# A change to a kernel

A Trainium2 kernel in raw Bass. Each change is traced through the code before it is run; then its result is given, and at the end why.

## The inputs

From the reference program:

~~~python
kernel_name = 'mk_seq_postln_d1_jaxref_r8_66d5f3'
~~~

The reference program's inputs, by name, type and shape:

~~~text
L0_attn_x: float32 [2, 2048, 128]
L0_attn_ln_gamma: float32 [128]
L0_attn_ln_beta: float32 [128]
L0_attn_in_proj_w: float32 [512, 128]
L0_attn_conv_w: float32 [256, 1, 4]
L0_attn_conv_b: float32 [256]
L0_attn_x_proj_w: float32 [96, 256]
L0_attn_dt_proj_w: float32 [256, 64]
L0_attn_dt_proj_b: float32 [256]
L0_attn_A_log: float32 [256, 16]
L0_attn_D: float32 [256]
L0_attn_out_proj_w: float32 [128, 256]
L0_ffn_Wg: float32 [128, 8]
L0_ffn_bg: float32 [8]
L0_ffn_W1: float32 [8, 128, 512]
L0_ffn_b1: float32 [8, 512]
L0_ffn_W2: float32 [8, 512, 128]
L0_ffn_b2: float32 [8, 128]
~~~

## The kernel

This version passes the check below. Parts that the changes do not touch are left out, as marked.

~~~python
from contextlib import ExitStack
import concourse.bass as bass
from concourse import mybir
ALU = mybir.AluOpType
ACT = mybir.ActivationFunctionType
BF16 = mybir.dt.bfloat16
F32 = mybir.dt.float32
U32 = mybir.dt.uint32
AX_X = mybir.AxisListType.X
P = 128
B, L, D = 2, 2048, 128
DI, N, RANK, TAPS = 256, 16, 64, 4
E, H = 8, 512
T = 512
UNITS = B * L // T
TT = T // P
HALVES = DI // P
CH = P // N
QUADS = 8
STEPS = 4 * QUADS
HK = H // P
XP = RANK + 2 * N
NTOK = B * L
MAXT = 2 * NTOK // P + E - 1
ROOM = NTOK // P
REGION = ROOM + 1
ROWS = 2 * NTOK + 2 * E * P
WIDE = 132
K_PARTS = {"base": E, "thresholds": ROOM, "numbers": MAXT, "lane": E, "one8": E, "idc": TT, "spare": 2 * E, "fold": 4 * 32}
K_AT = {}
CONSTS = 0
# ... lines 32 to 34 left out
FILLS = ("T", "u0", "u1", "z0", "z1", "x", "c", "dt0", "dt1")
FIRST_FILLS = ("T", "u0", "u1", "x", "dt0", "dt1", "c", "z0", "z1")
def fill_of(u, what):
    return 9 * u + (FILLS if u else FIRST_FILLS).index(what)
def mamba_moe(nc, consts, bcsel, du_d, xs, results, x, ln_gamma, ln_beta, in_proj_w, conv_w, conv_b, x_proj_w,
              dt_proj_w, dt_proj_b, A_log, Dskip, out_proj_w, Wg, bg, W1, b1, W2, b2, out):
    with ExitStack() as ctx:
        def sb(name, shape, dt=F32):
            return ctx.enter_context(nc.sbuf_tensor(name, shape, dt))
        def sem(name):
            return ctx.enter_context(nc.semaphore(name))
        def after(eng, semaphore, value):
            if value > 0:
                eng.wait_ge(semaphore, value)
# ... lines 49 to 72 left out
        def const(name):
            return kc[:, K_AT[name][0]:K_AT[name][1]]
# ... lines 75 to 101 left out
        flow = [sb(f"flow{r}", [P, 4, T]) for r in range(3)]
# ... lines 103 to 112 left out
        alog_nc = scratch[0:32, 2304:2432]
        b1_raw = scratch[0:32, 2432:2560]
        yg = sb("yg", [P, HALVES, T])
        res = sb("res", [P, TT, D])
        cst = sb("cst", [P, TT, 6])
        cmv = sb("cmv", [P, TT, 2])
        cveps = sb("cveps", [P, TT])
        crstd = sb("crstd", [P, TT])
        cnmean = sb("cnmean", [P, TT])
        cnmr = sb("cnmr", [P, TT])
        xn = [sb(f"xn{b}", [P, TT, WIDE]) for b in range(B)]
        xnT = sb("xnT", [P, T])
        lg = sb("lg", [P, TT, E])
        top = sb("top", [P, TT, 8])
        topi = sb("topi", [P, TT, 8], U32)
        topf = sb("topf", [P, 2, TT])
        oh = sb("oh", [P, 2, TT, E])
        taken = sb("taken", [P, TT, E], BF16)
        ex = sb("ex", [P, TT, E])
        esum = sb("esum", [P, TT])
        erec = sb("erec", [P, TT])
        rank = sb("rank", [P, TT, E])
        masked = sb("masked", [P, 2, TT, E])
        run = sb("run", [P, E])
        posf = sb("posf", [P, 2 * TT])
# ... lines 138 to 177 left out
        bank = [ctx.enter_context(nc.psum_tensor(f"bank{i}", [P, 512], F32)) for i in range(8)]
        dbank, Brep, ybank, fbank, mbank = bank[0:3], bank[3], bank[4], bank[5:7], bank[7]
# ... lines 180 to 209 left out
        s_du = sem("du_done")
        s_duw = [sem(f"du_written{b}") for b in range(2)]
        s_hi = sem("hi_part")
        s_r1 = sem("rest_done")
        s_mid = sem("mid_part")
        s_lo = sem("lo_part")
        s_dst = [sem(f"delta_parts_stacked{b}") for b in range(B)]
        s_br = sem("B_replicated")
        s_dul = [sem(f"du_spread{r}") for r in range(3)]
        s_dr = sem("delta_spread")
        s_ex = sem("decay_done")
        s_bu = sem("inflow_done")
        s_sc = sem("scan_done")
        s_st = sem("state_kept")
        s_hc = sem("hc_done")
        s_y = sem("y_added")
        s_yd = sem("y_gated")
        s_mf = sem("m_bank_filled")
        s_md = sem("m_bank_drained")
        s_cst = sem("ln1_stats")
        s_cag = sem("ln1_aggr")
        s_crs = sem("ln1_rstd")
        s_xn = sem("xn_done")
        s_top = sem("top_found")
        s_ti = sem("top_indexed")
# ... lines 235 to 259 left out
        e_pr = sem("row_probability")
        e_id = sem("destination_index")
        e_yp = sem("output_weighed")
        e_sc = [sem(f"results_scattered{r}") for r in range(8)]
        c_in = [sem(f"results_loaded{r}") for r in range(4)]
        c_1 = sem("pair_added")
        s_fs2 = sem("ln2_stats")
        s_fa2 = sem("ln2_aggr")
        s_fe2 = sem("ln2_eps_and_mean")
        s_fr2 = sem("ln2_rstd")
        s_fin = sem("final_done")
        s_out = [sem(f"out_stored{r}") for r in range(4)]
        def tile_of(q, j):
            return 16 * (q // 4) + 4 * j + q % 4
        block = ctx.enter_context(nc.Block())
        @block.sync
        def _(sp):
            def load_x(u):
                after(sp, s_md, 4 * (u - 4) + 1 if u >= 4 else 0)
                sp.dma_start(xin[u % 4][:], x[u % 2, bass.ds(u // 2 * T, T), :].rearrange("(t p) d -> p t d", p=P))\
                    .then_inc(s_x[u % 4], 16)
            def spread_du(Q):
                u, q = Q // QUADS, Q % QUADS
                sp.wait_ge(s_duw[u % 2], 64 * (u // 2 + 1))
                after(sp, s_sc, 4 * Q - 8)
                sp.dma_start(flow[Q % 3][:].rearrange("p j t -> p (j t)"),
                             du_d[u % 2, q // 4, q % 4].unsqueeze(0).broadcast_to([N, CH, 4 * T]))\
                    .then_inc(s_dul[Q % 3], 16)
            def store_du(u):
                sp.wait_ge(s_du, u + 1)
                after(sp, s_bu, QUADS * (u - 1))
                for j in range(4):
                    sp.dma_start(du_d[u % 2].rearrange("h m c (j t) -> j (m c) h t", j=4)[j],
                                 du[32 * j:32 * j + 32, :, :]).then_inc(s_duw[u % 2], 16)
            def stack(u, p):
                sp.wait_ge((s_hi, s_mid, s_lo)[p], u + 1)
                after(sp, s_dr, STEPS * (u - 1))
                for j in range(4):
                    sp.dma_start(dparts[u % 2][32 * p:32 * p + 32, j:j + 5:4, :],
                                 part[p][32 * j:32 * j + 32, :, :]).then_inc(s_dst[u % 2], 16)
            load_x(0)
            few = nc.allow_non_contiguous_dma(reason="a few hundred elements")
            few.__enter__()
# ... lines 303 to 309 left out
            for dst, src in ((gam, ln_gamma), (bet, ln_beta)):
                sp.dma_start(dst[:], src.unsqueeze(1)).then_inc(s_w, 16)
            for dst, src in ((cb, conv_b), (dtb, dt_proj_b), (dsk, Dskip)):
                sp.dma_start(dst[:], src.rearrange("(h p) -> p h", p=P)).then_inc(s_w, 16)
# ... lines 314 to 330 left out
            def host(j):
                nxt = j + 1 < UNITS
                spread_du(QUADS * j + 3)
                spread_du(QUADS * j + 4)
                spread_du(QUADS * j + 5)
                if j >= 1 and j + 3 < UNITS:
                    load_x(j + 3)
                spread_du(QUADS * j + 6)
                if nxt:
                    stack(j + 1, 0)
                    store_du(j + 1)
                spread_du(QUADS * j + 7)
                if nxt:
                    stack(j + 1, 1)
                if nxt:
                    stack(j + 1, 2)
                    for q in (8, 9, 10):
                        spread_du(QUADS * j + q)
                if j == 2:
                    sp.dma_start(w2_sb[:], W2.rearrange("e (k p) d -> p e k d", p=P)).then_inc(s_w3, 16)
                    sp.dma_start(b2_rep[:], b2.rearrange("e d -> (e d)").partition_broadcast(P)).then_inc(s_w3, 16)
# ... lines 352 to 362 left out
            def load_w1(n):
                e = sp.value_load(etab[0:1, n:n + 1], min_val=0, max_val=E - 1)
                after(sp, e_h, n - 3)
                sp.dma_start(w1r[n % 4], W1.rearrange("e d h -> (e d) h")[bass.ds(e * P, P), :]).then_inc(e_w[n % 4], 16)
            def load_tile(n):
                r = sp.value_load(rtab[0:1, n:n + 1], min_val=0, max_val=E * REGION + E - 1)
                after(sp, e_xT, n - 7)
                after(sp, e_ob, n - 7)
                sp.dma_start(xg[:, n % 8, :], xs[bass.ds(r * P, P), :]).then_inc(e_g[n % 8], 16)
# ... lines 372 to 377 left out
            def load_sum(u):
                after(sp, c_1, u - 3)
                for k in range(2):
                    sp.dma_start(ycomb[:, u % 4, k], results[bass.ds(NTOK * k + T * u, T), :]
                                 .rearrange("(t p) d -> p t d", p=P)).then_inc(c_in[u % 4], 16)
            def store(u):
                sp.wait_ge(s_fin, u + 1)
                sp.dma_start(out[u % 2, bass.ds(u // 2 * T, T), :].rearrange("(t p) d -> p t d", p=P),
                             final[u % 4]).then_inc(s_out[u % 4], 16)
# ... lines 387 to 399 left out
        def _(pool):
            chain = [0]
            def link(ins):
                chain[0] += 1
                ins.then_inc(s_k, 1)
                pool.wait_ge(s_k, chain[0])
# ... lines 406 to 409 left out
            def rsqrt(ve, rs, nm, product, moments, eps, done, u):
                nc.gpsimd.tensor_scalar(ve[:], moments[:, :, 1], eps, None, ALU.add).then_inc(done, 1)
                nc.gpsimd.tensor_scalar(nm[:], moments[:, :, 0], -1.0, None, ALU.mult).then_inc(done, 1)
                pool.wait_ge(done, 4 * u + 2)
                nc.gpsimd.tensor_tensor(rs[:], ve[:], minus_half[:], ALU.pow).then_inc(done, 1)
                pool.wait_ge(done, 4 * u + 3)
                nc.gpsimd.tensor_tensor(product[:], nm[:], rs[:], ALU.mult).then_inc(done, 1)
            def front_rstd(u):
                pool.wait_ge(s_fag, u + 1)
                after(pool, s_xh, u)
                rsqrt(veps, rstd, nmean, nmr, mv, 1e-6, s_frs, u)
            def back_rstd(u):
                pool.wait_ge(s_cag, u + 1)
                after(pool, s_xn, u)
                rsqrt(cveps, crstd, cnmean, cnmr, cmv, 1e-5, s_crs, u)
            def add_relu(u):
                pool.wait_ge(s_l1p, 3 * u + 3)
                nc.gpsimd.tensor_tensor(delta[:], delta[:], relu[:], ALU.add).then_inc(s_dl, 1)
            def rest_delta(u):
                pool.wait_ge(s_hi, u + 1)
                after(pool, s_mid, u)
                nc.gpsimd.tensor_tensor(rest[:], delta[:], part[0][:], ALU.subtract).then_inc(s_r1, 1)
            def low_delta(u):
                pool.wait_ge(s_mid, u + 1)
                after(pool, s_dst[(u - 1) % 2], 192 * ((u - 1) // 2 + 1) if u else 0)
                nc.gpsimd.tensor_tensor(part[2][:], rest[:], part[1][:], ALU.subtract).then_inc(s_lo, 1)
            def times_c(Q, pair):
                u, q = Q // QUADS, Q % QUADS
                pool.wait_ge(s_sc, 4 * Q + 2 * pair + 2)
                after(pool, s_y, Q - 1)
                if q == 0 and pair == 0:
                    pool.wait_ge(s_fd, fill_of(u, "c") + 1)
                if Q == 0 and pair == 0:
                    pool.wait_ge(s_fill, 16)
                two = slice(2 * pair, 2 * pair + 2)
                nc.gpsimd.tensor_tensor(hc[:, Q % 2, two, :], hs[:, Q % 2, two, :],
                                        Crep[u % 2][:].unsqueeze(1).broadcast_to([P, 2, T]), ALU.mult).then_inc(s_hc, 1)
            def shift_ex(u):
                pool.wait_ge(s_top, u + 1)
                nc.gpsimd.tensor_tensor(ex[:], top[:], top[:, :, 0:1].broadcast_to([P, TT, E]), ALU.subtract)\
                    .then_inc(s_exs, 1)
            def mask_ranks(u):
                pool.wait_ge(s_rk, u + 1)
                for k in range(2):
                    ins = nc.gpsimd.tensor_tensor(masked[:, k], oh[:, k], rank[:], ALU.mult)
                ins.then_inc(s_ma, 1)
            def places(u):
                pool.wait_ge(s_pf, u + 1)
                nc.gpsimd.tensor_copy(pos[u % 2][:], posf[:]).then_inc(s_po, 1)
            def tag_rows(u):
                pool.wait_ge(s_xn, u + 1)
                pool.wait_ge(s_er, u + 1)
                pool.wait_ge(s_ti, u + 1)
                row = xn[u % 2]
                nc.gpsimd.tensor_scalar(row[:, :, D], idc, float(T * u), None, ALU.add).then_inc(s_row, 1)
                nc.gpsimd.tensor_copy(row[:, :, D + 1], topi[:, :, 0]).then_inc(s_row, 1)
                nc.gpsimd.tensor_tensor(row[:, :, D + 2], ex[:, :, 0], erec[:], ALU.mult).then_inc(s_row, 1)
                nc.gpsimd.tensor_tensor(second[:], ex[:, :, 1], erec[:], ALU.mult).then_inc(s_row, 1)
                pool.wait_ge(s_row, 5 * u + 4)
                nc.gpsimd.tensor_tensor(row[:, :, D + 3], second[:], row[:, :, D + 2], ALU.subtract).then_inc(s_row, 1)
            def list_rows(u, n):
                if n == 0:
                    pool.wait_ge(s_po, u + 1)
                    pool.wait_ge(s_row, 5 * u + 5)
                    nc.gpsimd.tensor_tensor(carrier[:, u:u + 1], one8[:, 0:1], one8[:, 0:1], ALU.mult)
                nc.gpsimd.indirect_dma_start(
                    out=xs, out_offset=bass.IndirectOffsetOnAxis(ap=pos[u % 2][:, n:n + 1], axis=0),
                    in_=xn[u % 2][:, n % TT, :], in_offset=None).then_inc(s_scat[u % 2], 16)
            def host(j):
                late = j + 1 < UNITS
                add_at, rest_at, low_at = (6, 8, 10) if j else (8, 10, 12)
                for slot in range(2 * QUADS):
                    times_c(QUADS * j + slot // 2, slot % 2)
                    if j >= 1 and slot == 0 and j + 2 < UNITS:
                        front_rstd(j + 2)
                    if j == 0 and slot == 2:
                        front_rstd(2)
                    if j >= 2:
                        if slot == 1:
                            shift_ex(j - 2)
                        if slot == 2:
                            mask_ranks(j - 2)
                        if slot == 4:
                            places(j - 2)
                            tag_rows(j - 2)
                        if slot in (4, 5, 7, 11, 12, 13, 14, 15):
                            list_rows(j - 2, (4, 5, 7, 11, 12, 13, 14, 15).index(slot))
                    if slot == add_at and late:
                        add_relu(j + 1)
                    if slot == rest_at and late:
                        rest_delta(j + 1)
                    if slot == 9 and j >= 1:
                        back_rstd(j - 1)
                    if slot == low_at and late:
                        low_delta(j + 1)
# ... lines 505 to 522 left out
            nc.gpsimd.tensor_copy(fillb[:, :, D], spare[:, E:2 * E]).then_inc(s_idle, 1)
            nc.gpsimd.tensor_copy(fillb[:, :, D + 1], lane[:, E - 1:E].broadcast_to([P, E])).then_inc(s_idle, 1)
            add_relu(0)
            rest_delta(0)
# ... lines 527 to 545 left out
            def scatter(n):
                pool.wait_ge(e_id, n + 1)
                pool.wait_ge(e_ob, n + 1)
                nc.gpsimd.tensor_tensor(carrier[:, UNITS + n:UNITS + n + 1], one8[:, 0:1], one8[:, 0:1], ALU.mult)
                nc.gpsimd.indirect_dma_start(
                    out=results, out_offset=bass.IndirectOffsetOnAxis(ap=idn[:, n % 8:n % 8 + 1], axis=0),
                    in_=ybuf[:, n % 8, :], in_offset=None).then_inc(e_sc[n % 8], 16)
            for n in range(MAXT):
                scatter(n)
            for u in range(UNITS):
# ... lines 556 to 558 left out
                pool.wait_ge(s_fr2, 2 * u + 1)
                nc.gpsimd.tensor_tensor(fnmr[u % 4][:], fnmean[u % 4][:], frstd[u % 4][:], ALU.mult).then_inc(s_fr2, 1)
        @block.tensor
        def _(pe):
# ... lines 563 to 582 left out
            def front_bank(u, what):
                f = fill_of(u, what)
                after(pe, s_fd, f - 1)
                return fbank[f % 2]
            def drained(u, what):
                pe.wait_ge(s_fd, fill_of(u, what) + 1)
            def xhat_T(u):
                o = front_bank(u, "T")
                pe.wait_ge(s_xh, u + 1)
                for t in range(TT):
                    ins = nc.tensor.transpose(o[:, P * t:P * t + P], xhat[:, t, :], ident[:])
                ins.then_inc(s_ff, 1)
            def conv_u(u, h, taps):
                what = ("u0", "u1")[h]
                o = fbank[fill_of(u, what) % 2]
                if 0 in taps:
                    front_bank(u, what)
                    drained(u, "T")
                for k in taps:
                    ins = nc.tensor.matmul(o[:], wtapT[:, h, k, :], hT[u % 2][:, k:k + T],
                                           start=(k == 0), stop=(k == TAPS - 1))
                if TAPS - 1 in taps:
                    ins.then_inc(s_ff, 1)
            def proj_z(u, h):
                o = front_bank(u, ("z0", "z1")[h])
                nc.tensor.matmul(o[:], wzT[:, h, :], hT[u % 2][:, TAPS - 1:]).then_inc(s_ff, 1)
            def proj_x(u, hs_):
                o = fbank[fill_of(u, "x") % 2]
                if 0 in hs_:
                    front_bank(u, "x")
                    if u:
                        pe.wait_ge(s_silu, u + 1)
                    else:
                        pe.wait_ge(s_su, 1)
                for h in hs_:
                    ins = nc.tensor.matmul(o[0:XP, :], wxpT[:, h, :], uc[u % 3][:, h, :], start=(h == 0), stop=(h == 1))
                if 1 in hs_:
                    ins.then_inc(s_ff, 1)
            def spread_c(u):
                o = front_bank(u, "c")
                drained(u, "x")
                nc.tensor.matmul(o[:], bcs[RANK:XP, 1, :], xdbl[u % 2][RANK:XP, :]).then_inc(s_ff, 1)
            def proj_dt(u, h):
                o = front_bank(u, ("dt0", "dt1")[h])
                drained(u, "x")
                nc.tensor.matmul(o[:], wdtT[:, h, :], xdbl[u % 2][0:RANK, :]).then_inc(s_ff, 1)
            def spread_b(u):
                drained(u, "x")
                after(pe, s_bu, QUADS * u)
                nc.tensor.matmul(Brep[:], bcs[RANK:XP, 0, :], xdbl[u % 2][RANK:XP, :]).then_inc(s_br, 1)
            def spread_delta(G):
                u, g = G // STEPS, G % STEPS
                if g == 0:
                    pe.wait_ge(s_dst[u % 2], 192 * (u // 2 + 1))
                after(pe, s_sc, G - 2)
                nc.tensor.matmul(dbank[G % 3][:], sel[:, g // 4 % 4, :], dparts[u % 2][:, 4 * (g // 16) + g % 4, :])\
                    .then_inc(s_dr, 1)
            def add_states(Q):
                u, q = Q // QUADS, Q % QUADS
                pe.wait_ge(s_hc, 2 * Q + 2)
                if q % 4 == 0:
                    after(pe, s_yd, 2 * u + q // 4)
                for j in range(4):
                    ins = nc.tensor.matmul(ybank[32 * j:32 * j + 32, :], fold[:, q % 4, :], hc[:, Q % 2, j, :],
                                           start=(q % 4 == 0), stop=(q % 4 == 3))
                ins.then_inc(s_y, 1)
            def add_skip(u, h):
                nc.tensor.matmul(ybank[:], skip[:, h, :], uc[u % 3][:, h, :], start=False, stop=False)
            def out_proj(u, ts):
                if 0 in ts:
                    after(pe, s_md, 4 * u)
                    pe.wait_ge(s_yd, 2 * u + 2)
                for t in ts:
                    for h in range(HALVES):
                        ins = nc.tensor.matmul(mbank[:, P * t:P * t + P], yg[:, h, P * t:P * t + P], woutT[:, h, :],
                                               start=(h == 0), stop=(h == 1))
                if TT - 1 in ts:
                    ins.then_inc(s_mf, 1)
            def xn_T(u):
                pe.wait_ge(s_md, 4 * u + 1)
                pe.wait_ge(s_xn, u + 1)
                for t in range(TT):
                    ins = nc.tensor.transpose(mbank[:, P * t:P * t + P], xn[u % 2][:, t, 0:D], ident[:])
                ins.then_inc(s_mf, 1)
            def logits(u):
                pe.wait_ge(s_md, 4 * u + 2)
                for t in range(TT):
                    ins = nc.tensor.matmul(mbank[:, E * t:E * t + E], xnT[:, P * t:P * t + P], wg_sb[:])
                ins.then_inc(s_mf, 1)
            def ranks(u):
                pe.wait_ge(s_md, 4 * u + 3)
                pe.wait_ge(s_tk, u + 1)
                for t in range(TT + 1):
                    oo = mbank[:, E * t:E * t + E]
                    for s in range(t):
                        ins = nc.tensor.matmul(oo, ones[:], taken[:, s, :], start=(s == 0), stop=(t == TT and s == TT - 1))
                    if t < TT:
                        nc.tensor.matmul(oo, below[:], taken[:, t, :], start=(t == 0), stop=True)
                ins.then_inc(s_mf, 1)
            def host(j):
                late, early = j + 1 < UNITS, j + 2 < UNITS
                for g in range(STEPS):
                    spread_delta(STEPS * j + g)
                    if g >= 10 and g % 4 == 2:
                        add_states(QUADS * j + (g - 10) // 4)
                    if g in (2, 6) and j >= 1:
                        add_states(QUADS * j + (g - 10) // 4)
                    if g == 4 and j >= 2:
                        ranks(j - 2)
                    if j >= 1:
                        if g == 5:
                            add_skip(j - 1, 1)
                        if g == 13:
                            out_proj(j - 1, (0, 1))
                        if g == 15:
                            out_proj(j - 1, (2, 3))
                        if g == 25:
                            xn_T(j - 1)
                        if g == 29:
                            logits(j - 1)
                    if g == 19:
                        add_skip(j, 0)
                    if j == 0:
                        first_host(g)
                    else:
                        if late:
                            if g == 0:
                                spread_c(j + 1)
                            if g == 1:
                                proj_dt(j + 1, 0)
                            if g == 3:
                                proj_dt(j + 1, 1)
                        if early:
                            if g == 9:
                                xhat_T(j + 2)
                            if g == 11:
                                conv_u(j + 2, 0, (0, 1))
                            if g == 12:
                                conv_u(j + 2, 0, (2, 3))
                            if g == 16:
                                conv_u(j + 2, 1, (0, 1))
                            if g == 17:
                                conv_u(j + 2, 1, (2, 3))
                            if g == 20:
                                proj_z(j + 2, 0)
                            if g == 21:
                                proj_z(j + 2, 1)
                            if g == 27:
                                proj_x(j + 2, (0,))
                            if g == 28:
                                proj_x(j + 2, (1,))
                    if g == 31 and late:
                        spread_b(j + 1)
            def first_host(g):
                if g == 3:
                    proj_x(1, (0,))
                if g == 4:
                    proj_x(1, (1,))
                if g == 7:
                    spread_c(1)
                if g == 8:
                    proj_dt(1, 0)
                if g == 9:
                    proj_dt(1, 1)
                if g == 16:
                    xhat_T(2)
                if g == 18:
                    conv_u(2, 0, (0, 1))
                if g == 19:
                    conv_u(2, 0, (2, 3))
                if g == 21:
                    conv_u(2, 1, (0, 1))
                if g == 23:
                    conv_u(2, 1, (2, 3))
                if g == 24:
                    proj_z(2, 0)
                if g == 25:
                    proj_z(2, 1)
                if g == 29:
                    proj_x(2, (0,))
                if g == 30:
                    proj_x(2, (1,))
# ... lines 765 to 791 left out
            def x_T(n):
                pe.wait_ge(e_g[n % 8], 16 * (n // 8 + 1))
                after(pe, e_xe, n - 1)
                nc.tensor.transpose(xT_bank[n % 2][:, 0:P], xg[:, n % 8, 0:D], ident[:]).then_inc(e_xT, 1)
            def hidden(n):
                pe.wait_ge(e_xe, n + 1)
                pe.wait_ge(e_w[n % 4], 16 * (n // 4 + 1))
                after(pe, e_ge, n - 1)
                for k in range(HK):
                    ins = nc.tensor.matmul(h_bank[n % 2][:, P * k:P * k + P], w1r[n % 4][:, P * k:P * k + P],
                                           xTs[:, n % 2, :])
                ins.then_inc(e_h, 1)
            def output(n, e):
                pe.wait_ge(e_ge, n + 1)
                after(pe, e_ob, n - 1)
                for k in range(HK):
                    ins = nc.tensor.matmul(o_bank[n % 2][:, 0:D], hTs[:, n % 2, k, :],
                                           w2_sb[:].rearrange("p e k d -> p (e k d)")[:, bass.ds(e * (HK * D) + k * D, D)],
                                           start=(k == 0), stop=(k == HK - 1))
                ins.then_inc(e_o, 1)
# ... lines 812 to 823 left out
        def _(act):
            def setup():
                act.wait_ge(s_pT, 1)
                for h in range(HALVES):
                    nc.scalar.copy(wtapT[:, h].rearrange("p k c -> p (k c)"), bank[h][:]).then_inc(s_pe, 1)
                nc.scalar.copy(wzT[:].rearrange("p h c -> p (h c)"), bank[2][:, 0:256]).then_inc(s_pe, 1)
                nc.scalar.copy(woutT[:].rearrange("p h c -> p (h c)"), bank[2][:, 256:512]).then_inc(s_pe, 1)
                nc.scalar.copy(wxpT[:].rearrange("p h c -> p (h c)"), bank[3][:, 0:2 * XP]).then_inc(s_pe, 1)
                nc.scalar.copy(wdtT[:].rearrange("p h c -> p (h c)"), bank[3][0:RANK, 256:512]).then_inc(s_pe, 1)
                nc.scalar.copy(b1T[:], bank[4][:, 32:64]).then_inc(s_pe, 1)
                nc.scalar.activation(aexp[:], bank[4][:, 0:32], ACT.Exp).then_inc(s_pe, 1)
            def filled(u, what):
                f = fill_of(u, what)
                act.wait_ge(s_ff, f + 1)
                return fbank[f % 2]
            def xhats(u):
                act.wait_ge(s_frs, 4 * u + 4)
                after(act, s_ff, 9 * (u - 1) + 1 if u else 0)
                for t in range(TT):
                    ins = nc.scalar.activation(xhat[:, t, :], xin[u % 4][:, t, :], ACT.Identity, bias=nmr[:, t:t + 1],
                                               scale=rstd[:, t:t + 1])
                ins.then_inc(s_xh, 1)
            def h_evac(u):
                o = filled(u, "T")
                nc.scalar.copy(hT[u % 2][:, 0:TAPS - 1], hT[u % 2][:, T:]).then_inc(s_carry, 1)
                act.wait_ge(s_carry, u + 1)
                nc.scalar.activation(hT[u % 2][:, TAPS - 1:], o[:], ACT.Identity, bias=bet[:], scale=gam[:]).then_inc(s_fd, 1)
            def u_evac(u, h):
                o = filled(u, ("u0", "u1")[h])
                nc.scalar.activation(pre[:, 2 * h, :], o[:], ACT.Identity, bias=cb[:, h:h + 1]).then_inc(s_fd, 1)
            def z_evac(u, h):
                o = filled(u, ("z0", "z1")[h])
                nc.scalar.copy(pre[:, 2 * h + 1, :], o[:]).then_inc(s_fd, 1)
            def silus(u):
                act.wait_ge(s_fd, fill_of(u, "z1") + 1)
                after(act, s_yd, 2 * (u - 2))
                nc.scalar.activation(gated[u % 3][:], pre[:], ACT.Silu).then_inc(s_silu, 1)
            def xdbl_evac(u):
                o = filled(u, "x")
                after(act, s_br, u - 1)
                nc.scalar.copy(xdbl[u % 2][:], o[0:XP, :]).then_inc(s_fd, 1)
            def c_evac(u):
                o = filled(u, "c")
                after(act, s_hc, 2 * QUADS * (u - 1))
                nc.scalar.copy(Crep[u % 2][:], o[:]).then_inc(s_fd, 1)
            def abs_relu(u, h):
                if h == 0:
                    after(act, s_lo, u)
                    after(act, s_dl, u)
                o = filled(u, ("dt0", "dt1")[h])
                nc.scalar.activation(rest[:, h, :], o[:], ACT.Abs, bias=dtb[:, h:h + 1]).then_inc(s_abs, 1)
                nc.scalar.activation(relu[:, h, :], o[:], ACT.Relu, bias=dtb[:, h:h + 1]).then_inc(s_fd, 1)
            def exponential(u):
                act.wait_ge(s_abs, 2 * u + 2)
                nc.scalar.activation(rest[:], rest[:], ACT.Exp, scale=-1.0).then_inc(s_e, 1)
            def one_plus(u):
                act.wait_ge(s_e, u + 1)
                after(act, s_duw[(u - 1) % 2], 64 * ((u - 1) // 2 + 1) if u else 0)
                nc.scalar.activation(onep[:], rest[:], ACT.Copy, bias=1.0).then_inc(s_1pe, 1)
            def logarithm(u):
                act.wait_ge(s_1pe, u + 1)
                after(act, s_du, u)
                after(act, s_r1, u)
                nc.scalar.activation(logp[:], onep[:], ACT.Ln).then_inc(s_ln, 1)
            def hi_part(u):
                act.wait_ge(s_dl, u + 1)
                after(act, s_r1, u)
                after(act, s_dst[(u - 1) % 2], 192 * ((u - 1) // 2) + 64 if u else 0)
                nc.scalar.copy(part[0][:], delta[:]).then_inc(s_hi, 1)
            def mid_part(u):
                act.wait_ge(s_r1, u + 1)
                after(act, s_lo, u)
                after(act, s_dst[(u - 1) % 2], 192 * ((u - 1) // 2 + 1) if u else 0)
                nc.scalar.copy(part[1][:], rest[:]).then_inc(s_mid, 1)
            def decay(G):
                u, g = G // STEPS, G % STEPS
                act.wait_ge(s_dr, G + 1)
                ch = tile_of(g // 4, g % 4)
                nc.scalar.activation(dbank[G % 3][:], dbank[G % 3][:], ACT.Exp, scale=negA[:, ch:ch + 1]).then_inc(s_ex, 1)
            def keep(Q):
                act.wait_ge(s_sc, 4 * Q + 4)
                nc.scalar.copy(state[:, Q // QUADS % 2, Q % QUADS, :], hs[:, Q % 2, :, T - 1]).then_inc(s_st, 1)
            def xns(u):
                act.wait_ge(s_crs, 4 * u + 4)
                after(act, s_scat[u % 2], 128 * (u // 2))
                for t in range(TT):
                    ins = nc.scalar.activation(xn[u % 2][:, t, 0:D], res[:, t, :], ACT.Identity, bias=cnmr[:, t:t + 1],
                                               scale=crstd[:, t:t + 1])
                ins.then_inc(s_xn, 1)
            def xnT_evac(u):
                act.wait_ge(s_mf, 4 * u + 2)
                nc.scalar.copy(xnT[:], mbank[:]).then_inc(s_md, 1)
            def gate_exp(u):
                act.wait_ge(s_exs, u + 1)
                nc.scalar.activation(ex[:], ex[:], ACT.Exp).then_inc(s_gex, 1)
            def host(j):
                late, early = j + 1 < UNITS, j + 2 < UNITS
                for g in range(STEPS):
                    decay(STEPS * j + g)
                    if g % 4 == 2 and QUADS * j + g // 4 >= 1:
                        keep(QUADS * j + g // 4 - 1)
                    if g == 6 and j >= 2:
                        gate_exp(j - 2)
                    if g == 23 and j >= 1:
                        xns(j - 1)
                    if g == 26 and j >= 1:
                        xnT_evac(j - 1)
                    if j == 0:
                        first_host(g)
                        continue
                    if late:
                        if g == 1:
                            c_evac(j + 1)
                        if g == 2:
                            abs_relu(j + 1, 0)
                        if g == 4:
                            abs_relu(j + 1, 1)
                        if g == 5:
                            exponential(j + 1)
                        if g == 6:
                            one_plus(j + 1)
                        if g == 8:
                            logarithm(j + 1)
                        if g == 16:
                            hi_part(j + 1)
                        if g == 20:
                            mid_part(j + 1)
                    if early:
                        if g == 7:
                            xhats(j + 2)
                        if g == 10:
                            h_evac(j + 2)
                        if g == 14:
                            u_evac(j + 2, 0)
                        if g == 18:
                            u_evac(j + 2, 1)
                        if g == 21:
                            z_evac(j + 2, 0)
                        if g == 22:
                            z_evac(j + 2, 1)
                        if g == 24:
                            silus(j + 2)
                        if g == 29:
                            xdbl_evac(j + 2)
            def first_host(g):
                if g == 1:
                    silus(1)
                if g == 5:
                    xdbl_evac(1)
                if g == 8:
                    c_evac(1)
                if g == 9:
                    abs_relu(1, 0)
                if g == 10:
                    abs_relu(1, 1)
                if g == 11:
                    exponential(1)
                if g == 12:
                    one_plus(1)
                if g == 13:
                    logarithm(1)
                if g == 14:
                    xhats(2)
                if g == 17:
                    h_evac(2)
                if g == 20:
                    hi_part(1)
                if g == 21:
                    u_evac(2, 0)
                if g == 24:
                    mid_part(1)
                    u_evac(2, 1)
                if g == 25:
                    z_evac(2, 0)
                if g == 26:
                    z_evac(2, 1)
                if g == 28:
                    silus(2)
                if g == 31:
                    xdbl_evac(2)
# ... lines 1004 to 1020 left out
            z_evac(0, 0)
            z_evac(0, 1)
            h_evac(1)
            hi_part(0)
            act.wait_ge(s_fd, fill_of(0, "z1") + 1)
            nc.scalar.activation(sz[0], pre[:, 1:4:2, :], ACT.Silu).then_inc(s_silu, 1)
            mid_part(0)
            u_evac(1, 0)
            u_evac(1, 1)
            z_evac(1, 0)
            z_evac(1, 1)
            act.wait_ge(s_negA, 1)
            for j in range(UNITS):
                host(j)
            last = UNITS - 1
            keep(QUADS * UNITS - 1)
            gate_exp(last - 1)
            xns(last)
            xnT_evac(last)
            gate_exp(last)
            def gelu(n, e):
                act.wait_ge(e_h, n + 1)
                after(act, e_o, n - 1)
                for k in range(HK):
                    ins = nc.scalar.activation(hTs[:, n % 2, k, :], h_bank[n % 2][:, P * k:P * k + P], ACT.Gelu,
                                               bias=b1T[:, bass.ds(e * HK + k, 1)])
                ins.then_inc(e_ge, 1)
# ... lines 1048 to 1058 left out
        def _(dve):
# ... lines 1060 to 1062 left out
            def moments(st, src, mvar, s1, s2, u):
                for t in range(TT):
                    ins = nc.vector.bn_stats(st[:, t, :], src[:, t, :])
                ins.then_inc(s1, 1)
                dve.wait_ge(s1, u + 1)
                for t in range(TT):
                    ins = nc.vector.bn_aggr(mvar[:, t, :], st[:, t, :])
                ins.then_inc(s2, 1)
            def front_stats(u):
                dve.wait_ge(s_x[u % 4], 16 * (u // 4 + 1))
                after(dve, s_frs, 4 * u)
                moments(bst, xin[u % 4], mv, s_fst, s_fag, u)
            front_stats(0)
            dve.wait_ge(s_w, 16 * 12)
            for h in range(HALVES):
                for k in range(TAPS):
                    nc.vector.tensor_scalar(wtap_raw[:, h, k, :], win_raw[:, h, :], cw[:, h, k:k + 1], None,
                                            ALU.mult).then_inc(s_tap, 1)
            nc.vector.tensor_copy(alog_nc.rearrange("g (n i) -> g n i", i=CH),
                                  alog_raw.rearrange("g (i n) -> g n i", i=CH)).then_inc(s_al, 1)
# ... lines 1083 to 1085 left out
            for h in range(HALVES):
                nc.vector.tensor_scalar(skip[:, h, :], ident[:], dsk[:, h:h + 1], None, ALU.mult)
            nc.vector.tensor_scalar(negA[:], aexp[:], -1.0, None, ALU.mult).then_inc(s_negA, 1)
            def log1p(u):
                dve.wait_ge(s_ln, u + 1)
                nc.vector.scalar_tensor_tensor(onep[:], onep[:], 1.0, rest[:], ALU.subtract, ALU.subtract).then_inc(s_l1p, 1)
                dve.wait_ge(s_l1p, 3 * u + 1)
                nc.vector.tensor_tensor(logp[:], logp[:], onep[:], ALU.subtract).then_inc(s_l1p, 1)
                dve.wait_ge(s_l1p, 3 * u + 2)
                nc.vector.tensor_tensor(logp[:], logp[:], rest[:], ALU.min).then_inc(s_l1p, 1)
            def delta_u(u):
                dve.wait_ge(s_dl, u + 1)
                after(dve, s_duw[(u - 1) % 2], 64 * ((u - 1) // 2 + 1) if u else 0)
                nc.vector.tensor_tensor(du[:], delta[:], uc[u % 3], ALU.mult).then_inc(s_du, 1)
            def inflow(Q):
                u, q = Q // QUADS, Q % QUADS
                dve.wait_ge(s_dul[Q % 3], 16 * (Q // 3 + 1))
                if q == 0:
                    dve.wait_ge(s_br, u + 1)
                nc.vector.tensor_tensor(flow[Q % 3][:], flow[Q % 3][:], Brep[:].unsqueeze(1).broadcast_to([P, 4, T]),
                                        ALU.mult).then_inc(s_bu, 1)
            def scan(G):
                Q, j = G // 4, G % 4
                dve.wait_ge(s_ex, G + 1)
                if j == 0:
                    dve.wait_ge(s_bu, Q + 1)
                    after(dve, s_hc, 2 * (Q - 1))
                    after(dve, s_st, Q - 1)
                nc.vector.tensor_tensor_scan(hs[:, Q % 2, j, :], dbank[G % 3][:], flow[Q % 3][:, j, :],
                                             state[:, Q // QUADS % 2, Q % QUADS, j:j + 1], ALU.mult, ALU.add)\
                    .then_inc(s_sc, 1)
            def post(u, h):
                dve.wait_ge(s_y, QUADS * u + 4 * h + 4)
                if h == 0:
                    after(dve, s_mf, 4 * u - 3)
                nc.vector.tensor_tensor(yg[:, h, :], ybank[:], sz[u % 3][:, h, :], ALU.mult).then_inc(s_yd, 1)
            def residual(u):
                dve.wait_ge(s_mf, 4 * u + 1)
                after(dve, s_xn, u)
                nc.vector.scalar_tensor_tensor(res[:].rearrange("p t d -> p (t d)"),
                                               xin[u % 4][:].rearrange("p t d -> p (t d)"), 2.0, mbank[:],
                                               ALU.mult, ALU.add).then_inc(s_md, 1)
            def back_stats(u):
                dve.wait_ge(s_md, 4 * u + 1)
                after(dve, s_crs, 4 * u)
                moments(cst, res, cmv, s_cst, s_cag, u)
            def best_two(u):
                dve.wait_ge(s_mf, 4 * u + 3)
                nc.vector.tensor_tensor(lg[:], mbank[:, 0:TT * E].rearrange("p (t e) -> p t e", e=E),
                                        bg_rep[:].unsqueeze(1).broadcast_to([P, TT, E]), ALU.add).then_inc(s_md, 1)
                dve.wait_ge(s_md, 4 * u + 3)
                after(dve, s_exs, u)
# ... lines 1138 to 1145 left out
            def one_hots(u):
                dve.wait_ge(s_ti, u + 1)
                nc.vector.tensor_copy(topf[:], topi[:, :, 0:2].rearrange("p t k -> p k t")).then_inc(s_tf, 1)
                dve.wait_ge(s_tf, u + 1)
                after(dve, s_ma, u)
                nc.vector.tensor_tensor(oh[:], lane.unsqueeze(1).unsqueeze(1).broadcast_to([P, 2, TT, E]),
                                        topf[:].unsqueeze(3).broadcast_to([P, 2, TT, E]), ALU.is_equal).then_inc(s_oh, 1)
                dve.wait_ge(s_oh, u + 1)
                after(dve, s_mf, 4 * u)
                nc.vector.tensor_tensor(taken[:], oh[:, 0], oh[:, 1], ALU.add).then_inc(s_tk, 1)
            def ranks(u):
                dve.wait_ge(s_mf, 4 * u + 4)
                after(dve, s_ma, u)
                counts = mbank[:, 0:(TT + 1) * E].rearrange("p (t e) -> p t e", e=E)
                nc.vector.tensor_tensor(rank[:], counts[:, 0:TT, :], run[:].unsqueeze(1).broadcast_to([P, TT, E]),
                                        ALU.add).then_inc(s_rk, 1)
                dve.wait_ge(s_rk, u + 1)
                nc.vector.tensor_tensor(run[:], run[:], counts[:, TT, :], ALU.add).then_inc(s_md, 1)
            def place(u):
                dve.wait_ge(s_gex, u + 1)
                nc.vector.reduce_sum(esum[:], ex[:], AX_X).then_inc(s_es, 1)
                dve.wait_ge(s_es, u + 1)
                after(dve, s_row, 5 * u)
                nc.vector.reciprocal(erec[:], esum[:]).then_inc(s_er, 1)
                dve.wait_ge(s_ma, u + 1)
                after(dve, s_po, u)
                nc.vector.reduce_sum(posf[:], masked[:].rearrange("p k t e -> p (k t) e"), AX_X).then_inc(s_pf, 1)
            def host(j):
                late = j + 1 < UNITS
                log_at, du_at = (11, 17) if j else (16, 21)
                for g in range(STEPS):
                    if g % 4 == 0:
                        inflow(QUADS * j + g // 4)
                    scan(STEPS * j + g)
                    if j == 0 and g == 3:
                        front_stats(2)
                    if g == 5 and j >= 2:
                        ranks(j - 2)
                    if g == 7 and j >= 1:
                        post(j - 1, 1)
                    if g == 9 and j >= 2:
                        place(j - 2)
                    if g == log_at and late:
                        log1p(j + 1)
                    if g == 15 and j >= 1:
                        residual(j - 1)
                    if g == 16 and j >= 1:
                        back_stats(j - 1)
                    if g == du_at and late:
                        delta_u(j + 1)
                    if g == 24:
                        post(j, 0)
                    if g == 27 and j + 3 < UNITS:
                        front_stats(j + 3)
                    if g == 30 and j >= 1:
                        best_two(j - 1)
                    if g == 31 and j >= 1:
                        one_hots(j - 1)
# ... lines 1204 to 1221 left out
            def plan(ins):
                planned[0] += 1
                ins.then_inc(s_plan, 1)
                dve.wait_ge(s_plan, planned[0])
# ... lines 1226 to 1241 left out
            def x_evac(n):
                dve.wait_ge(e_xT, n + 1)
                after(dve, e_h, n - 1)
                nc.vector.tensor_copy(xTs[:, n % 2, :], xT_bank[n % 2][:, 0:P]).then_inc(e_xe, 1)
            def row_facts(n):
# ... lines 1247 to 1254 left out
                nc.vector.scalar_tensor_tensor(prob[:, r], row[:, D + 3:D + 4], is_second[:, r], row[:, D + 2:D + 3],
                                               ALU.mult, ALU.add).then_inc(e_pr, 1)
                after(dve, e_sc[n % 8], 16 * (n // 8))
                nc.vector.scalar_tensor_tensor(idn[:, r], is_second[:, r], float(NTOK), row[:, D:D + 1],
                                               ALU.mult, ALU.add).then_inc(e_id, 1)
            def finish_tile(n, e):
                r = slice(n % 8, n % 8 + 1)
# ... lines 1262 to 1265 left out
                dve.wait_ge(e_pr, n + 1)
                nc.vector.tensor_scalar(yprob[:, n % 2, :], ytmp[:, n % 2, :], prob[:, r], None, ALU.mult).then_inc(e_yp, 1)
                dve.wait_ge(e_yp, n + 1)
                dve.wait_ge(e_k1, n + 1)
                nc.vector.scalar_tensor_tensor(ybuf[:, n % 8, :], xg[:, n % 8, 0:D], is_first[:, r], yprob[:, n % 2, :],
                                               ALU.mult, ALU.add).then_inc(e_ob, 1)
            dve.wait_ge(s_w3, 32)
            chosen = {}
# ... lines 1274 to 1281 left out
            def add_pair(u):
                dve.wait_ge(c_in[u % 4], 32 * (u // 4 + 1))
                after(dve, s_fin, u - 3)
                nc.vector.tensor_tensor(total[u % 4], ycomb[:, u % 4, 0], ycomb[:, u % 4, 1], ALU.add).then_inc(c_1, 1)
                dve.wait_ge(c_1, u + 1)
                after(dve, s_fa2, u - 1)
                for t in range(TT):
                    ins = nc.vector.bn_stats(fst[u % 2][:, t, :], total[u % 4][:, t, :])
                ins.then_inc(s_fs2, 1)
            def moments2(u):
                dve.wait_ge(s_fs2, u + 1)
                after(dve, s_fe2, 2 * (u - 3))
                for t in range(TT):
                    ins = nc.vector.bn_aggr(fmv[u % 4][:, t, :], fst[u % 2][:, t, :])
                ins.then_inc(s_fa2, 1)
                dve.wait_ge(s_fa2, u + 1)
                after(dve, s_fr2, 2 * (u - 3))
                nc.vector.tensor_scalar(fveps[u % 4][:], fmv[u % 4][:, :, 1], 1e-5, None, ALU.add).then_inc(s_fe2, 1)
                nc.vector.tensor_scalar(fnmean[u % 4][:], fmv[u % 4][:, :, 0], -1.0, None, ALU.mult).then_inc(s_fe2, 1)
            for u in range(UNITS):
                add_pair(u)
                moments2(u)
_INS = ["L0_attn_x", "L0_attn_ln_gamma", "L0_attn_ln_beta", "L0_attn_in_proj_w", "L0_attn_conv_w", "L0_attn_conv_b",
        "L0_attn_x_proj_w", "L0_attn_dt_proj_w", "L0_attn_dt_proj_b", "L0_attn_A_log", "L0_attn_D",
        "L0_attn_out_proj_w", "L0_ffn_Wg", "L0_ffn_bg", "L0_ffn_W1", "L0_ffn_b1", "L0_ffn_W2", "L0_ffn_b2"]
def kernel(**inputs):
# ... lines 1308 to 1312 left out
    for name in _INS:
        a = np.ascontiguousarray(inputs[name])
        arrays[name] = a
        args.append(nc.dram_tensor(name, a.shape, mybir.dt.from_np(a.dtype), kind="ExternalInput").ap())
# ... lines 1317 to 1329 left out
    made = [nc.dram_tensor(n, arrays[n].shape, F32, kind="ExternalInput").ap() for n in ("consts", "bcsel")]
    du_d = nc.dram_tensor("du_d", (2, HALVES, 4, CH, 4 * T), F32, kind="Internal").ap()
    xs = nc.dram_tensor("xs", ((E * REGION + E) * P, WIDE), F32, kind="Internal").ap()
    results = nc.dram_tensor("results", (ROWS, D), F32, kind="Internal").ap()
    out = nc.dram_tensor("out", (B, L, D), F32, kind="ExternalOutput").ap()
# ... lines 1335 to 1338 left out
~~~

## The check

Each version is built for the chip and then run in the instruction-level simulator with its race detector on. The run must end, and the outputs must be finite and agree with the reference within bounds. A version can fail by a data race, a semaphore race, a deadlock, NaN or inf, wrong values, a read of memory that it has not written, or a refusal by the build. The simulator fills memory that was never written with NaN and refuses most reads of bytes that still belong to an earlier tile.

## Change 1, to the kernel above

~~~diff
--- before.py
+++ after.py
@@ -122,6 +122,7 @@
         cnmr = sb("cnmr", [P, TT])
         xn = [sb(f"xn{b}", [P, TT, WIDE]) for b in range(B)]
         xnT = sb("xnT", [P, T])
+        Bcopy = xnT
         lg = sb("lg", [P, TT, E])
         top = sb("top", [P, TT, 8])
         topi = sb("topi", [P, TT, 8], U32)
@@ -219,6 +220,8 @@
         s_dr = sem("delta_spread")
         s_ex = sem("decay_done")
         s_bu = sem("inflow_done")
+        s_bc = sem("B_copied")
+        s_bp = sem("inflow_pairs_done_by_pool")
         s_sc = sem("scan_done")
         s_st = sem("state_kept")
         s_hc = sem("hc_done")
@@ -269,6 +272,9 @@
         s_fr2 = sem("ln2_rstd")
         s_fin = sem("final_done")
         s_out = [sem(f"out_stored{r}") for r in range(4)]
+        POOL_QUAD = 6
+        def inflows_before(Q):
+            return Q - (Q + QUADS - 1 - POOL_QUAD) // QUADS
         def tile_of(q, j):
             return 16 * (q // 4) + 4 * j + q % 4
         block = ctx.enter_context(nc.Block())
@@ -287,7 +293,8 @@
                     .then_inc(s_dul[Q % 3], 16)
             def store_du(u):
                 sp.wait_ge(s_du, u + 1)
-                after(sp, s_bu, QUADS * (u - 1))
+                after(sp, s_bu, inflows_before(QUADS * (u - 1)))
+                after(sp, s_bp, 2 * (u - 1))
                 for j in range(4):
                     sp.dma_start(du_d[u % 2].rearrange("h m c (j t) -> j (m c) h t", j=4)[j],
                                  du[32 * j:32 * j + 32, :, :]).then_inc(s_duw[u % 2], 16)
@@ -444,6 +451,14 @@
                 two = slice(2 * pair, 2 * pair + 2)
                 nc.gpsimd.tensor_tensor(hc[:, Q % 2, two, :], hs[:, Q % 2, two, :],
                                         Crep[u % 2][:].unsqueeze(1).broadcast_to([P, 2, T]), ALU.mult).then_inc(s_hc, 1)
+            def inflow_pair(u, pair):
+                Q = QUADS * u + POOL_QUAD
+                two = slice(2 * pair, 2 * pair + 2)
+                if pair == 0:
+                    pool.wait_ge(s_dul[Q % 3], 16 * (Q // 3 + 1))
+                    pool.wait_ge(s_bc, u + 1)
+                nc.gpsimd.tensor_tensor(flow[Q % 3][:, two, :], flow[Q % 3][:, two, :],
+                                        Bcopy[:].unsqueeze(1).broadcast_to([P, 2, T]), ALU.mult).then_inc(s_bp, 1)
             def shift_ex(u):
                 pool.wait_ge(s_top, u + 1)
                 nc.gpsimd.tensor_tensor(ex[:], top[:], top[:, :, 0:1].broadcast_to([P, TT, E]), ALU.subtract)\
@@ -480,6 +495,8 @@
                 add_at, rest_at, low_at = (6, 8, 10) if j else (8, 10, 12)
                 for slot in range(2 * QUADS):
                     times_c(QUADS * j + slot // 2, slot % 2)
+                    if slot in (9, 10):
+                        inflow_pair(j, slot - 9)
                     if j >= 1 and slot == 0 and j + 2 < UNITS:
                         front_rstd(j + 2)
                     if j == 0 and slot == 2:
@@ -628,7 +645,8 @@
                 nc.tensor.matmul(o[:], wdtT[:, h, :], xdbl[u % 2][0:RANK, :]).then_inc(s_ff, 1)
             def spread_b(u):
                 drained(u, "x")
-                after(pe, s_bu, QUADS * u)
+                after(pe, s_bu, inflows_before(QUADS * u))
+                after(pe, s_bc, u)
                 nc.tensor.matmul(Brep[:], bcs[RANK:XP, 0, :], xdbl[u % 2][RANK:XP, :]).then_inc(s_br, 1)
             def spread_delta(G):
                 u, g = G // STEPS, G % STEPS
@@ -900,6 +918,10 @@
                 act.wait_ge(s_dr, G + 1)
                 ch = tile_of(g // 4, g % 4)
                 nc.scalar.activation(dbank[G % 3][:], dbank[G % 3][:], ACT.Exp, scale=negA[:, ch:ch + 1]).then_inc(s_ex, 1)
+            def copy_b(u):
+                act.wait_ge(s_br, u + 1)
+                after(act, s_mf, 4 * (u - 2) + 3)
+                nc.scalar.copy(Bcopy[:], Brep[:]).then_inc(s_bc, 1)
             def keep(Q):
                 act.wait_ge(s_sc, 4 * Q + 4)
                 nc.scalar.copy(state[:, Q // QUADS % 2, Q % QUADS, :], hs[:, Q % 2, :, T - 1]).then_inc(s_st, 1)
@@ -912,6 +934,7 @@
                 ins.then_inc(s_xn, 1)
             def xnT_evac(u):
                 act.wait_ge(s_mf, 4 * u + 2)
+                act.wait_ge(s_bp, 2 * min(u + 2, UNITS))
                 nc.scalar.copy(xnT[:], mbank[:]).then_inc(s_md, 1)
             def gate_exp(u):
                 act.wait_ge(s_exs, u + 1)
@@ -928,6 +951,8 @@
                         xns(j - 1)
                     if g == 26 and j >= 1:
                         xnT_evac(j - 1)
+                    if g == 6:
+                        copy_b(j)
                     if j == 0:
                         first_host(g)
                         continue
@@ -1108,7 +1133,10 @@
                 Q, j = G // 4, G % 4
                 dve.wait_ge(s_ex, G + 1)
                 if j == 0:
-                    dve.wait_ge(s_bu, Q + 1)
+                    if Q % QUADS == POOL_QUAD:
+                        dve.wait_ge(s_bp, 2 * (Q // QUADS) + 2)
+                    else:
+                        dve.wait_ge(s_bu, inflows_before(Q + 1))
                     after(dve, s_hc, 2 * (Q - 1))
                     after(dve, s_st, Q - 1)
                 nc.vector.tensor_tensor_scan(hs[:, Q % 2, j, :], dbank[G % 3][:], flow[Q % 3][:, j, :],
@@ -1174,7 +1202,7 @@
                 late = j + 1 < UNITS
                 log_at, du_at = (11, 17) if j else (16, 21)
                 for g in range(STEPS):
-                    if g % 4 == 0:
+                    if g % 4 == 0 and g // 4 != POOL_QUAD:
                         inflow(QUADS * j + g // 4)
                     scan(STEPS * j + g)
                     if j == 0 and g == 3:
~~~

### Trace

1. Hunks in diff order.
 - `Bcopy = xnT`: a second name for the [128, 512] fp32 buffer.
 - New semaphores `s_bc`, `s_bp`.
 - `POOL_QUAD = 6` and `inflows_before(Q)`.
 - `store_du`: the `s_bu` threshold is recounted and an `s_bp` wait is added.
 - `inflow_pair` on GpSimd, in slots 9 and 10: `flow[Q % 3]`, `Bcopy`.
 - `spread_b`: recounted `s_bu`, new `s_bc` wait, bank 3.
 - `copy_b` on ScalarE at g = 6: reads `Brep` (bank 3), writes `xnT`.
 - `xnT_evac` gains an `s_bp` wait.
 - `scan` selects `s_bp` or the recounted `s_bu`.
 - DVE skips `inflow` at g = 24.

2. Recount. `inflows_before(Q) = Q - (Q + 1) // 8`. Q = 6 gives 6 (quads 0..5). Q = 7 gives 6, Q = 8 gives 7. Q = 15 gives 13, which is 0..14 without 6 and 14. Q = 64 gives 64 - 8 = 56. In `scan`, Q = 7 waits for `inflows_before(8)` = 7, exactly the increment of inflow 7. Q = 5 waits for 6. The helper agrees with what DVE issues.

3. Who prepares quad 8u + 6 before its scan? Two Pool instructions write flow rows 0:2 and 2:4, each incrementing `s_bp`; the scan waits for `2 * u + 2`. Unit 0 waits for 2, unit 3 for 8, unit 7 for 16. Pool waits for `s_dul[Q % 3]` at `16 * (Q // 3 + 1)`: Q = 6 gives slot 0 at 48 (quads 0, 3, 6); Q = 62 gives slot 2 at 336, with quads 2, 5, ..., 62 being 21 loads. Could the load of Q + 3 add to that count early? It needs `s_sc >= 4 * Q + 4`, so scan Q has finished and therefore `s_bp` was met. Both the flow slot reuse and the semaphore count are ordered.

4. `store_du(u)` overwrites `du_d[u % 2]`, last read by unit u - 2. For u = 2 it waits for `s_bu` 7 and `s_bp` 2. Inflows 0..5 and 7 plus the Pool pair all consumed their loads. For u = 7: 42 inflows and 12 Pool increments, all of units 0..5. The removed coverage of quad 6 is restored by `s_bp`.

5. Brep reuse. `spread_b(1)` waits for `s_bu` 7 and `s_bc` 1: all seven DVE readers and the ScalarE reader of unit 0. `spread_b(7)` waits for 49 and 7. PE writes of bank 3 therefore follow every reader.

6. Bcopy written before Pool reads: `copy_b(u)` waits for `s_br >= u + 1`, and Pool waits for `s_bc >= u + 1`. Does the copy destroy xnT before `logits`? In host j the buffer holds the xnT of unit j - 2. For j = 2 the wait is `s_mf` 3, which is the logits of unit 0 after fills 1 and 2; for j = 7 it is 23 = 4 * 5 + 3. For j = 0 and 1 no xnT exists yet.

7. Does copy j overwrite a Bcopy that Pool still reads? For j >= 2, `xnT_evac(j - 2)` in host j - 1 already waited for `s_bp` 2j. For j = 1 no such evacuation ran. However, ScalarE has passed decay 38, whose `spread_delta(38)` waits for `s_sc` 36, beyond scan 24, and scan 24 waited for `s_bp` 2. That closes through three engines.

8. The reverse direction: `xnT_evac(u)` in host u + 1 waits for `2 * min(u + 2, UNITS)`. u = 0 waits for 4, u = 6 for 16, and u = 7 after the loop for 16. Eight units give exactly 16, so the final wait is reachable.

9. Deadlock candidate: DVE g = 24 waits for Pool slot 10. Slot 9 needs scans through g = 19 and `s_bc` from ScalarE g = 6. Slot 10's `times_c(8j + 5, 0)` needs `s_sc` at 22 within the unit and `s_y >= 8j + 4`, given by PE `add_states(8j + 3)` at g = 22. That has q = 3, so it needs no `s_yd`. Earlier Pool work needs `hi_part` at ScalarE g = 16, or for j = 0 `log1p` at DVE g = 16. For j = 0 the `rest_delta` of slot 10 follows the new pair; `low_delta` follows it for j >= 1. `back_rstd` follows pair 0 and feeds `xns` at ScalarE g = 23. The load of quad 8j + 6 follows `load_x(j + 3)`, which needs `residual(j - 1)` at DVE g = 15. None needs scan 24. ScalarE's g = 26 wait needs only these Pool instructions. No cycle appears.

10. Legality. GpSimd touches only SBUF: `flow` and `Bcopy`; the PSUM read is made by ScalarE. Shapes are [128, 2, 512] on all sides, with the broadcast on an unsqueezed free dimension. Everything is fp32, and no new buffer is allocated. Values remain du times B.

11. Bank 3 now has two reading engines. Is `copy_b` ordered against `inflow`? At g = 6 ScalarE has `keep(8j)` with `s_sc >= 32j + 4`, and decay 6 with the same scan count. `inflow(8j + 1)` is issued at DVE g = 4, after scan 3, so nothing orders its Brep read against the copy. The inflow covers 2048 elements, over 2 us at 0.96 GHz; one spread plus one 512-column decay can finish inside that. The overlap is plausible. The Trainium skill's PSUM page states that two engines in one bank and quadrant at once collide, reads against reads included, and that the readers may return wrong data. Both accesses are reads, so no byte changes and no write/read order is missing. Whether the check counts such a pair is not settled by the printed lines.

12. Weighing. The count changes, alias lifetime and waits close on all trips. Every conflicting pair with a writer is ordered. What remains is the read/read bank sharing of step 11: a genuine hazard on silicon, but a fault in the check only if its bank rule covers two readers. The riskiest new access in terms of bytes is `copy_b(j)` over xnT, closed by `after(act, s_mf, 4 * (u - 2) + 3)`. The forecast is a pass, with a data race by bank conflict as the alternative.

Verdict before the run: it passes the check (chance of passing: 66 in 100).

### Result

The version failed with a data race.

~~~text
PsumBankConflict: PSUM bank conflict (core 0): DVE READ(bank3) and the earlier Activation READ(bank3) both use PSUM bank 3, partitions 0-31, and nothing orders them: the earlier instruction is Activation instruction #52 and engine DVE is only synchronized with Activation instructions through #46.
Prior Instruction I-9620 : ACT TensorCopy wait:S[B_replicated]>=1 out=[dt.float32@xnT_set:[[512, 128], [1, 512]]] in=[dt.float32@bank3_set:[[512, 128], [1, 512]]]  update:S[B_copied]++1
Current Instruction I-13576 : DVE TensorTensor wait:S[du_spread1]>=16 out=[dt.float32@flow1_set:[[2048, 128], [1, 2048]]] in=[dt.float32@flow1_set:[[2048, 128], [1, 2048]], dt.float32@bank3_set:[[512, 128], [0, 4], [1, 512]]] op=AluOpType.mult  update:S[inflow_done]++1
~~~

## Trying a fix

Step 11 found this pair: Activation #52 is `copy_b(0)`, and DVE, synchronized only through #46, issues `inflow(1)`, waiting on `du_spread1`. `copy_b` at g = 6 set it off. The repair must place every copy between `spread_b(u)` and its unit's first inflow.

~~~diff
--- before.py
+++ after.py
@@ -952,5 +952,5 @@
                     if g == 26 and j >= 1:
                         xnT_evac(j - 1)
-                    if g == 6:
+                    if g == 0:
                         copy_b(j)
                     if j == 0:
@@ -1128,4 +1128,5 @@
                 if q == 0:
                     dve.wait_ge(s_br, u + 1)
+                    dve.wait_ge(s_bc, u + 1)
                 nc.vector.tensor_tensor(flow[Q % 3][:], flow[Q % 3][:], Brep[:].unsqueeze(1).broadcast_to([P, 4, T]),
                                         ALU.mult).then_inc(s_bu, 1)
~~~

The copy follows earlier inflows through `spread_b`, and every inflow of its unit now follows `s_bc`. At g = 0 it needs only decay 32j, hence scan 32j - 2, and the logits of unit j - 2, so no cycle appears. For j = 1, scan 24 has already met `s_bp` 2. The remaining risk is unit 0, whose `spread_b(0)` likely stands in left-out lines before the loop, or a fault that the first hid. Chance of passing: 88 in 100.

The patched version passed the check.

The pass confirms that the two orders close the pair: `copy_b` after `spread_b`, and each unit's first `inflow` after `s_bc`. The patched version was not run on a chip. The patch cures the fault. The cause's "must" is false: a copy between two later inflows, with both waits, would do. "Needs only" omits `act.wait_ge(s_br, u + 1)`. In "scan 32j - 2" the number is the count of `s_sc`; the last scan needed is `scan(32 * j - 3)`. The place of `spread_b(0)` was a guess at left-out lines.

## Why change 1 failed

The rule that decides the case stands in the message and in the Trainium skill's PSUM page: two engines on one bank and quadrant collide, reads against reads included. In the original kernel, DVE was the only reader of `Brep` in the hosts. A chip is exposed too: when the streams overlap, the page reports `PSUM_COLLISION`, status 1004, and mostly wrong data for the readers. The overlap on a chip is not run.

The trace in hindsight. Step 11 had the pair and then discounted it: "Both accesses are reads, so no byte changes and no write/read order is missing." That argument concerns bytes, while the bank rule concerns the two accesses themselves. The page it cited covers two readers expressly. The printed list of the check names a data race and does not say whether a bank conflict is one, so the phrase "Whether the check counts such a pair is not settled by the printed lines" was fair; the run settled it. It still carried too much weight against a rule that covers the pair.

Step 12 calls the sharing "a genuine hazard on silicon", yet forecasts a pass because every conflicting pair "with a writer" is ordered. An unordered pair already in hand should have decided the forecast as a data race.

The recounts in steps 2 to 7 hold: 7, 49 and 56 inflows, 42 for `store_du(7)`, and `s_mf` 23. Step 9's waits also agree with the printed code.

To carry over. When a change lets a second engine read a PSUM bank in the same 32-partition quadrant, look for an order between the two reads, direct or through other engines, on this trip and on the next, as if one were a write. Sharing the semaphore that announces the PE fill (`s_br` here) starts both readers and orders neither.
